# A change to a kernel

A Trainium2 kernel in Tile. Each change is traced through the code before it is run; then its result is given, and at the end why.

## The inputs

From the reference program:

~~~python
kernel_name = 'mk_adj_preln_d4_adj_256_99dc60'
~~~

The reference program's inputs, by name, type and shape:

~~~text
x: float32 [4096, 256]
adj: int32 [4096, 4096]
L0_gnn_positions: float32 [4096, 3]
L0_gnn_curv_feats: float32 [4096, 6]
L0_gnn_W: float32 [256, 256]
L0_gnn_a_l: float32 [8, 32]
L0_gnn_a_r: float32 [8, 32]
L0_gnn_Wc: float32 [8, 6]
L0_gnn_gate: float32 []
L1_gnn_W: float32 [256, 256]
L1_gnn_b_W: float32 [256]
L1_gnn_a_vec: float32 [512]
L1_gnn_b_a: float32 [1]
L2_gnn_W: float32 [256, 256]
L2_gnn_a: float32 [512, 1]
L2_gnn_wtrans: float32 [512, 256]
L3_gnn_W: float32 [4, 64, 256]
L3_gnn_b: float32 [4, 64]
~~~

## The kernel

This version passes the check below. Parts that the changes do not touch are left out, as marked.

~~~python
import math
from contextlib import ExitStack
import concourse.bass as bass
import concourse.tile as tile
from concourse import mybir
from concourse.masks import make_identity
from concourse._compat import with_exitstack
F32 = mybir.dt.float32
BF16 = mybir.dt.bfloat16
I32 = mybir.dt.int32
U32 = mybir.dt.uint32
FP16 = mybir.dt.float16
# ... lines 13 to 18 left out
C = 256
KC = C // P
H0, D0, CF = 8, 32, 6
# ... lines 22 to 30 left out
def gnn_dense(
    ctx: ExitStack,
# ... lines 33 to 56 left out
):
# ... lines 58 to 66 left out
    ctx.enter_context(tc.manual_schedule())
    const = ctx.enter_context(tc.tile_pool(name="const", bufs=1))
    small = ctx.enter_context(tc.tile_pool(name="small", bufs=4))
    xpool = ctx.enter_context(tc.tile_pool(name="xpool", bufs=1))
    dram = ctx.enter_context(tc.tile_pool(name="scratch", bufs=1, space=DRAM))
# ... lines 72 to 83 left out
    def load_w(pool, src, name):
        w = pool.tile([P, KC, src.shape[1]], F32, name=name)
        nc.scalar.dma_start(w, src.rearrange("(k p) f -> p k f", p=P))
        return w
    def load(pool, src, name):
        t = pool.tile(list(src.shape), F32, name=name)
        nc.scalar.dma_start(t, src)
        return t
    def load_row(pool, src, n, name):
        t = pool.tile([n, src.shape[1]], F32, name=name)
        nc.scalar.dma_start(t, bcast_rows(src, n, src.shape[1]))
# ... lines 95 to 146 left out
        waiting = None
# ... lines 148 to 172 left out
        tiles, steps, nmax, den = {}, {}, {}, {}
# ... lines 174 to 205 left out
    with tc.tile_pool(name="l0", bufs=1) as l0:
# ... lines 207 to 255 left out
                ps = l0ps.tile([P, P], BF16, name="pt")
# ... lines 257 to 309 left out
        ) as ps_t, tc.tile_pool(name="l0_o", bufs=1, space=PSUM) as ps_o:
# ... lines 311 to 315 left out
                    a = l0w.tile([P, CH], I32, name="adj")
# ... lines 317 to 396 left out
    with tc.tile_pool(name="l1", bufs=1) as l1:
# ... lines 398 to 432 left out
        ) as ps_t, tc.tile_pool(
# ... lines 434 to 450 left out
    with tc.tile_pool(name="l2", bufs=1) as l2:
# ... lines 452 to 471 left out
        ) as ps_t, tc.tile_pool(
# ... lines 473 to 520 left out
    with tc.tile_pool(name="l3", bufs=1) as l3:
# ... lines 522 to 543 left out
        ) as ps_t, tc.tile_pool(name="l3_o", bufs=2, space=PSUM) as ps_o:
# ... lines 545 to 549 left out
                    now["mask"] = l3w.tile([P, N], BF16, name="mask")
                    nc.vector.tensor_scalar(now["mask"], e, 0.0, None, op0=OP.is_ge)
# ... lines 552 to 586 left out
RG = 4 * P
EC = 9
# ... lines 589 to 602 left out
def gnn_lists(
    ctx: ExitStack,
# ... lines 605 to 628 left out
):
# ... lines 630 to 634 left out
    NH = NB // HB
    SB = P // SEG
    KP = P
# ... lines 638 to 642 left out
    ctx.enter_context(tc.manual_schedule(engines={nc.tensor.engine}))
    const = ctx.enter_context(tc.tile_pool(name="const", bufs=1))
    small = ctx.enter_context(tc.tile_pool(name="small", bufs=4))
    dram = ctx.enter_context(tc.tile_pool(name="scratch", bufs=1, space=DRAM))
    nc.scalar.preload_act_table_set("natural_log_exp_and_others")
    def load(pool, src, name):
        t = pool.tile(list(src.shape), F32, name=name)
        nc.scalar.dma_start(t, src)
        return t
    def load_row(pool, src, n, name):
        t = pool.tile([n, src.shape[1]], F32, name=name)
        nc.scalar.dma_start(t, bcast_rows(src, n, src.shape[1]))
        return t
    def store(dst, src):
        nc.scalar.dma_start(dst, src)
    def store_two(dst, t, src):
        store(dst[(t - 1) * P : (t + 1) * P, :].rearrange("(i p) c -> p i c", p=P), src)
# ... lines 660 to 697 left out
    g_pool = ctx.enter_context(tc.tile_pool(name="g", bufs=G))
    rows12 = [const.tile([P, 2, ROW1], F32, name=f"row12_{i}") for i in range(2)]
    behind = {}
# ... lines 701 to 703 left out
    def centred(work, xt, mv):
# ... lines 705 to 708 left out
        behind["r"] = nc.vector.tensor_scalar(
# ... lines 710 to 722 left out
        pt = bank(ps, "pt")[:, :C].rearrange("p (k c) -> p k c", k=KC)
# ... lines 724 to 742 left out
    def fetch(pool, src, shape, name, dtype=F32, bufs=3):
        a = pool.tile(shape, dtype, name=name, bufs=bufs)
        nc.sync.dma_start(a, src)
# ... lines 746 to 794 left out
    ) as find, tc.tile_pool(name="work0", bufs=2) as work, tc.tile_pool(
# ... lines 796 to 798 left out
    ) as ps_t, tc.tile_pool(name="a_b", bufs=2, space=PSUM) as ps_b, tc.tile_pool(
        name="a_o", bufs=1, space=PSUM
    ) as ps_o:
# ... lines 802 to 815 left out
        same = keep.tile([P, SB], F32, name="same")
# ... lines 817 to 869 left out
        slot = keep.tile([P, KMAX + KX], F32, name="slot")
# ... lines 871 to 879 left out
        at = keep.tile([P, NT], F32, name="at")
# ... lines 881 to 964 left out
                    fill=0.0, base=base, channel_multiplier=step,
                )
        def later_weights():
            nc.scalar.dma_start(w1_s, w1.rearrange("(k p) f -> p k f", p=P))
            nc.scalar.dma_start(w2_s, w2_t.rearrange("(k p) f -> p k f", p=P))
            a1_s = load(keep, a1, "a1_s")
            a2_s = load(keep, a2, "a2_s")
            b1p_s = load(keep, b1_p, "b1p_s")
            ba_s = load_row(keep, ba1, P, "ba_s")
            nc.scalar.dma_start(bias1, bcast_rows(b1, P, C))
            nc.scalar.dma_start(wcat1[:, :, :C], w1_t.rearrange("(k p) f -> p k f", p=P))
            for row in rows12:
                nc.vector.memset(row[:, :, 0:1], 1.0)
            pairs = {}
            for name, a_s in (("1", a1_s), ("2", a2_s)):
                pairs[name] = keep.tile([P, KC, 2], F32, name=f"pair{name}")
                nc.vector.tensor_copy(pairs[name][:, :, 0], a_s[:, KC : 2 * KC])
                nc.vector.tensor_copy(pairs[name][:, :, 1], a_s[:, 0:KC])
            through(wcat1[:, :, C:], w1_s, lambda k: pairs["1"][:, k, :])
            through(wcat2, w2_s, lambda k: pairs["2"][:, k, :])
            a12 = keep.tile([P, KC], F32, name="a12")
            nc.vector.tensor_add(a12, a1_s[:, 0:KC], a1_s[:, KC : 2 * KC])
            nc.vector.tensor_copy(b1_rep, b1p_s[:, :, None].to_broadcast([P, KC, P]))
            ps = bank(ps_t, "pt")[:, :1]
            for k in range(KC):
                nc.tensor.matmul(
                    ps, lhsT=b1_rep[:, k, :], rhs=a12[:, k : k + 1], start=(k == 0), stop=(k == KC - 1)
                )
            nc.vector.tensor_add(cst, ps, ba_s)
        key_t, kps, masks = {}, {}, {}
        def on_dve(r, k):
            return r < 2 and k % 2 == 0
        def piece(r, k):
            a = find.tile([P, PB, RG], I32, name="adj", bufs=5)
            nc.sync.dma_start(a, adj_l[r, k].rearrange("p (b r) -> p b r", r=RG))
            m = masks[r, k] = find.tile([P, PB, RG], BF16, name="mask", bufs=4)
            if on_dve(r, k):
                nc.vector.tensor_scalar(m, a, 0.0, 0.5, op0=OP.is_gt, op1=OP.subtract)
            else:
                nc.scalar.activation(m, a, AF.Sign, bias=minus_half, scale=1.0)
            if k * PB // (RG // P) == r:
                d = bass.AP(
                    tensor=m.tensor, offset=m.offset + k * PB % (RG // P) * P,
                    ap=[m.ap[0], [RG + P, PB], [1, P]],
                )
                nc.vector.tensor_tensor(
                    d, d, off_diag[0 if on_dve(r, k) else 1][:, None, :].to_broadcast([P, PB, P]),
                    op=OP.min,
                )
        def pack(r, k):
            if k % 2 == 0:
                return
            for b in range((k - 1) * PB, (k + 1) * PB):
                h, at = divmod(b, HB)
                q, j = divmod(at, KP // CT)
                if at == 0:
                    kps[h] = bank(ps_k, "kps")
                    nc.tensor.matmul(kps[h][:KP, :RG], lhsT=lift_b, rhs=ones_b, start=True, stop=False)
                k_b, i = divmod(b, PB)
                nc.tensor.matmul(
                    kps[h][j * CT : (j + 1) * CT, :RG], lhsT=enc[0 if on_dve(r, k_b) else 1][:, q, :],
                    rhs=masks[r, k_b][:, i, :], start=False, stop=(at >= HB - KP // CT),
                )
            del masks[r, k - 1], masks[r, k]
            if (k + 1) * PB % HB == 0:
                h = k * PB // HB
                ps = kps.pop(h)[:KP, :RG]
                some = find.tile([P, RG], F32, name="some", bufs=1)
                nc.scalar.activation(some[:KP], ps, AF.Sign)
                key_t[r, h] = find.tile([P, RG], F32, name="key_t", bufs=2 * NH)
                nc.vector.scalar_tensor_tensor(
                    key_t[r, h][:KP], some[:KP], seg_of[:KP, h : h + 1], ps, op0=OP.mult, op1=OP.add
                )
        def rank(t):
            r, i = divmod(t, RG // P)
            src = bank(ps_t, "pt")[:, : NH * KP]
            for h in range(NH):
                nc.tensor.transpose(
                    src[:, h * KP : (h + 1) * KP], key_t[r, h][:KP, i * P : (i + 1) * P], ident[:KP, :KP]
                )
# ... lines 1045 to 1051 stand in the diff
        of0 = [{} for _ in range(NT)]
        rstd0 = {}
        def norm0(t):
            q, i = divmod(t, 4)
            if i == 0:
                rstd0[q] = (
                    find.tile([P, 4, 2], F32, name="mv0"), find.tile([P, 4], F32, name="rstd0", bufs=3)
                )
            mv, rstd = rstd0[q]
            xt = find.tile([P, C], F32, name="xt", bufs=4)
            nc.sync.dma_start(xt, tile_rows(x_in, t))
            of0[t]["r"] = centred(find, xt, mv[:, i, :])
            if i == 3:
                inverse(rstd, mv[:, :, 1])
        def turn0(t):
            of0[t]["hT"] = transposed(find, ps_t, of0[t].pop("r"))
        def rows0(t):
            rstd = rstd0[t // 4][1][:, t % 4 : t % 4 + 1]
            pp = times(ps_t, of0[t].pop("hT"), wcat0, C + 2 * H0)
            row = find.tile([P, ROW0], F32, name="row0", bufs=3)
            nc.scalar.activation(row[:, : C + H0], pp[:, : C + H0], AF.Copy, scale=rstd)
            nc.scalar.activation(own0[:, t, 0, :H0], pp[:, C + H0 :], AF.Copy, scale=rstd)
            nc.gpsimd.tensor_copy(row[:, C + H0 :], cv[:, t, :])
            store(tile_rows(table0, t), row)
            if t % 4 == 3:
                split(*(own0[:, t - 3 : t + 1, i] for i in range(3)))
        def decode(key, cols, rest):
            t, n = key.shape[1:]
            def tmp(name, dtype=I32):
                return find.tile([P, t * n], dtype, name=f"{name}{n}", tag=f"{name}{n}", bufs=1)
            k_i, seg, top_i, bits = tmp("k_i"), tmp("seg"), tmp("top"), tmp("bits", F32)
            left = tmp("left", F32)
            nc.vector.tensor_copy(k_i.rearrange("p (t k) -> p t k", k=n), key)
            nc.vector.tensor_scalar(
                seg, k_i, SEG, 4, op0=OP.logical_shift_right, op1=OP.logical_shift_left
            )
            nc.vector.tensor_scalar(bits.bitcast(I32), k_i, (1 << SEG) - 1, None, op0=OP.bitwise_and)
            nc.vector.tensor_copy(bits, bits.bitcast(I32))
            nc.vector.tensor_scalar(top_i, bits.bitcast(I32), 23, None, op0=OP.logical_shift_right)
            nc.vector.scalar_tensor_tensor(
                cols, seg.rearrange("p (t k) -> p t k", k=n), -126.0,
                top_i.rearrange("p (t k) -> p t k", k=n), op0=OP.add, op1=OP.add,
            )
            nc.vector.tensor_scalar(top_i, top_i, 23, None, op0=OP.logical_shift_left)
            nc.vector.tensor_sub(bits, bits, top_i.bitcast(F32))
            nc.vector.tensor_sub(
                left.rearrange("p (t k) -> p t k", k=n), key,
                top_i.bitcast(F32).rearrange("p (t k) -> p t k", k=n),
            )
            nc.vector.scalar_tensor_tensor(
                rest, bits.rearrange("p (t k) -> p t k", k=n), 0.0,
                left.rearrange("p (t k) -> p t k", k=n), op0=OP.is_gt, op1=OP.mult,
            )
        lists = {}
        def fails(s, value, bound, op=OP.is_gt):
            nc.vector.scalar_tensor_tensor(bad[:, s], value, bound, bad[:, s], op0=op, op1=OP.add)
        def columns(q, n):
            s = slice(q, q + n)
            K = KMAX + KX
            def tmp(name, *shape):
                return find.tile([P, GT, *shape], F32, name=name, bufs=1)[:, :n]
            cols, rest = tmp("cols", K), tmp("rest", KMAX)
            decode(keys[:, s, :], cols[:, :, :KMAX], rest)
            for i in range(n):
                nc.vector.max(out=more[:, q + i, :], in_=rest[:, i, :])
            more_i = find.tile([P, GT, 8], I32, name="more_i", bufs=1)[:, :n]
            bit_i = find.tile([P, GT, 8, SEG], I32, name="bit_i", bufs=1)[:, :n]
            other = tmp("other", 8, SEG)
            nc.vector.tensor_copy(more_i, more[:, s, :])
            nc.vector.tensor_tensor(
                bit_i, more_i[:, :, :, None].to_broadcast([P, n, 8, SEG]),
                powers[:, None, None, :].to_broadcast([P, n, 8, SEG]), op=OP.bitwise_and,
            )
            nc.vector.tensor_scalar(
                more_i, more_i, SEG, 4, op0=OP.logical_shift_right, op1=OP.logical_shift_left
            )
            nc.vector.tensor_tensor(
                other, more_i[:, :, :, None].to_broadcast([P, n, 8, SEG]),
                col_no[:, None, None, :].to_broadcast([P, n, 8, SEG]), op=OP.add,
            )
            nc.vector.scalar_tensor_tensor(
                other, bit_i, 0.0, other, op0=OP.is_gt, op1=OP.mult
            )
            for i in range(n):
                nc.vector.max(out=cols[:, i, KMAX:], in_=other[:, i].rearrange("p k s -> p (k s)"))
            fails(s, cols[:, :, K - 1], 0.0)
            is_ = find.tile([P, GT, 2, K], F32, name="is_", bufs=1)[:, :n]
            for i, bound in enumerate((0.0, float(NE))):
                nc.vector.tensor_scalar(is_[:, :, i, :], cols, bound, None, op0=OP.is_gt)
            all_, lasts = tmp("all_", 2), find.tile([P, GT, 2], F32, name="lasts")[:, :n]
            nc.vector.tensor_reduce(all_, is_, AX.X, OP.add)
            nc.vector.tensor_reduce(lasts, is_[:, :, :, :KMAX], AX.X, OP.add)
            nc.vector.tensor_sub(degree[:, s, 0], all_[:, :, 0], all_[:, :, 1])
            nc.any.tensor_copy(degree[:, s, 1], all_[:, :, 1])
            both = find.tile([P, GT, 2, K], FP16, name="both")[:, :n]
            nc.vector.tensor_scalar(
                both[:, :, 1, :], cols, float(-MID), FRACTION, op0=OP.add, op1=OP.mult
            )
            lists[q] = (is_, lasts, both)
        def places(q, n):
            s = slice(q, q + n)
            K = KMAX + KX
            is_, lasts, both = lists.pop(q)
            ps = bank(ps_t, "pt")[:, : 4 * n].rearrange("p (a t) -> p a t", a=4)
            nc.tensor.matmul(ps[:, 0, :], lhsT=below, rhs=degree[:, s, 0], start=True, stop=True)
            nc.tensor.matmul(ps[:, 1, :], lhsT=up_to, rhs=degree[:, s, 1], start=True, stop=True)
            for i in range(2):
                nc.tensor.matmul(ps[:, 2 + i, :], lhsT=ones, rhs=degree[:, s, i], start=True, stop=True)
            def tmp(name, *shape):
                return find.tile([P, GT, *shape], F32, name=name, bufs=1)[:, :n]
            end, first, step = tmp("end"), tmp("first", 2), tmp("step", 2)
            nc.vector.tensor_scalar(end, ps[:, 3, :], -1.0, float(HALF), op0=OP.mult, op1=OP.add)
            nc.vector.tensor_scalar(
                end, end, float(LATE * P - HALF), second, op0=OP.min, op1=OP.mult
            )
            nc.vector.scalar_tensor_tensor(
                at[:, s], ps[:, 0, :], room, end, op0=OP.add, op1=OP.add
            )
            nc.vector.tensor_scalar(at_late[:, s], ps[:, 1, :], float(HALF), None, op0=OP.add)
            nc.scalar.copy(of_tile[:, s, :], ps[:, 2:, :].rearrange("p a t -> p t a"))
            for i, a in enumerate((at, at_late)):
                nc.vector.scalar_tensor_tensor(
                    minus[:, s, i], a[:, s], -2.0, degree[:, s, i], op0=OP.mult, op1=OP.subtract
                )
            nc.vector.tensor_sub(first[:, :, 0], at[:, s], lasts[:, :, 1])
            nc.vector.tensor_sub(step[:, :, 0], at_late[:, s], first[:, :, 0])
            nc.vector.tensor_sub(step[:, :, 1], lasts[:, :, 0], degree[:, s, 1])
            nc.vector.tensor_add(first[:, :, 1], at[:, s], step[:, :, 1])
            nc.vector.tensor_sub(step[:, :, 1], at_late[:, s], first[:, :, 1])
            nc.vector.tensor_add(step[:, :, 1], step[:, :, 1], lasts[:, :, 1])
            place_, late = tmp("place_", K), is_[:, :, 1, :]
            for i, (a, b) in enumerate(((0, KMAX), (KMAX, K))):
                shape = [P, n, b - a]
                nc.vector.tensor_tensor(
                    late[:, :, a:b], late[:, :, a:b], step[:, :, i : i + 1].to_broadcast(shape),
                    op=OP.mult,
                )
                nc.vector.tensor_tensor(
                    place_[:, :, a:b], first[:, :, i : i + 1].to_broadcast(shape),
# ... lines 1191 to 1201 stand in the diff
                return find.tile([P, NT], F32, name=name, bufs=1)
            fails(every, keys[:, :, KMAX - 1], 0.0)
            fails(every, more[:, :, 7], 0.0)
            fails(every, at, from_, OP.is_lt)
            fails(every, at_late, floor, OP.is_lt)
            end, over, any_ = tmp("end_"), tmp("over"), tmp("any_")
            nc.vector.tensor_add(end, at, degree[:, :, 0])
            fails(every, end, to)
            fails(every, of_tile[:, :, 0], float(LATE * P))
            nc.vector.tensor_add(over, of_tile[:, :, 0], of_tile[:, :, 1])
            fails(every, over, float(EC * P))
            nc.vector.tensor_add(any_, degree[:, :, 0], degree[:, :, 1])
            nc.vector.tensor_add(any_, any_, loop)
            fails(every, any_, 0.5, OP.is_lt)
        def mark(t):
            st = of0[t]["st"] = find.tile([P, EC * P], BF16, name="st", bufs=7)
            marked(find, t, st)
        def find_edges(t):
            st, both = of0[t]["st"], of0[t].pop("list")
            K = KMAX + KX
            pe = bank(ps_t, "pt")[:, : EC * K].rearrange("p (c k) -> p c k", c=EC)
            nc.tensor.matmul(pe, lhsT=ident_b, rhs=edge, start=True, stop=False)
            for c in range(EC):
                for i in range(2):
                    nc.tensor.matmul(
                        pe[:, c, :], lhsT=st[:, c * P : (c + 1) * P], rhs=both[:, i, :],
                        start=False, stop=(c == EC - 1 and i == 1),
                    )
            near = find.tile([P, EC, K], F32, name="near", bufs=1)
            nc.scalar.activation(near, pe, AF.Abs, bias=half_less, scale=1.0)
            to_col = find.tile([P, EC], F32, name="to_col")
            nc.vector.tensor_reduce(to_col, near, AX.X, OP.min)
            nc.vector.scalar_tensor_tensor(
                to_col, to_col, 1.0 / FRACTION, last_col, op0=OP.mult, op1=OP.min
            )
            nc.vector.tensor_scalar(nbr[:, t, :], to_col, -1.0, 0.0, op0=OP.add, op1=OP.max)
        def begin0(t):
            of0[t]["x"] = fetch(work, tile_rows(x_in, t), [P, C], "x", bufs=4)
            of0[t]["g"] = gather_early(t, table0, ROW0, g_pool)
        def begin0_late(t):
            gather_late(t, of0[t]["g"], table0, ROW0)
        V0 = H0 + CF
        def before0(t):
            st = of0[t].pop("st")
            b = of0[t]["b"] = bank(ps_b, "pb")
            pe = b[:, : (EC + 1) * V0].rearrange("p (c k) -> p c k", c=EC + 1)
            for c in range(EC + 1):
                for i in range(3):
                    lhs = ident_b if c == SELF else st[:, c * P : (c + 1) * P]
                    nc.tensor.matmul(
                        pe[:, c, :], lhsT=lhs, rhs=upper(own0[:, t, i, :]), start=(i == 0),
                        stop=(i == 2 and c < SELF),
                    )
            nc.tensor.matmul(
                pe[:, SELF, :], lhsT=ident_b, rhs=noloop[:, t : t + 1].to_broadcast([P, V0]),
                start=False, stop=True,
            )
            s = of0[t]["s"] = work.tile([P, EC, P], F32, name="s_f")
            for a, b in ((0, 8), (8, EC)):
                pt = bank(ps_t, "pt", BF16)[:, : (b - a) * P].rearrange("p (c r) -> p c r", r=P)
                for c in range(a, b):
                    nc.tensor.transpose(pt[:, c - a, :], st[:, c * P : (c + 1) * P], ident_b)
                nc.scalar.copy(s[:, a:b, :], pt)
        def score0(t):
# ... lines 1266 to 1272 stand in the diff
        def turn_d(t):
            pd = of0[t]["b"][: EC * CF, 160 : 160 + P]
            nc.tensor.transpose(pd, of0[t].pop("d").rearrange("p c f -> p (c f)"), ident)
            d_t = of0[t]["d_t"] = work.tile([EC * CF, P], F32, name="d_t")
            nc.scalar.activation(d_t, pd, AF.Abs)
        def curve(t):
            pc = of0[t]["b"][:, 288 : 288 + EC * H0]
            nc.tensor.matmul(
                pc, lhsT=of0[t].pop("d_t"), rhs=wc_b.rearrange("p c h -> p (c h)"), start=True, stop=True
            )
        def weigh0(t):
            g, e, b = of0[t]["g"], of0[t].pop("e"), of0[t].pop("b")
            K = EC + 1
            pc = b[:, 288 : 288 + EC * H0].rearrange("p (c h) -> p c h", h=H0)
            nc.vector.tensor_add(e[:, :EC, :], e[:, :EC, :], pc)
            w = b[:, 400 : 400 + K * H0].rearrange("p (k h) -> p k h", h=H0)
            nc.scalar.activation(w, e, AF.Exp)
            nc.scalar.activation(g[:, :, C : C + H0], e, AF.Exp)
            gh = heads(g[:, :, :C], H0)
            nc.vector.tensor_mul(gh, gh, w[:, :, :, None].to_broadcast([P, K, H0, D0]))
        def attend0(t):
            g, s_f = of0[t].pop("g"), of0[t].pop("s")
            o = of0[t]["o"] = bank(ps_o, "o")[:, : C + H0]
            summed(o, s_f, g, C + H0, [(ident, g[:, SELF, : C + H0])])
        def finish0(t):
            o, x = of0[t].pop("o"), of0[t].pop("x")
            nc.vector.reciprocal(inv[0][:, t, :], o[:, C:])
            y = work.tile([P, H0, D0], F32, name="y")
            nc.vector.tensor_mul(
                y, o[:, :C].rearrange("p (h d) -> p h d", h=H0),
                inv[0][:, t, :, None].to_broadcast([P, H0, D0]),
            )
            nc.vector.tensor_add(x, x, y.rearrange("p h d -> p (h d)"))
            of0[t]["r"], of0[t]["rstd"] = normed(work, x)
            store(tile_rows(xs[0], t), x)
        def turn1(t):
            of0[t]["hT"] = transposed(work, ps_t, of0[t].pop("r"))
        def rows1(t):
            rstd = of0[t].pop("rstd")
            pp = times(ps_t, of0[t].pop("hT"), wcat1, C + 2)
            row = rows12[t // 2 % len(rows12)][:, t % 2, :]
            nc.scalar.activation(row[:, 1:], pp[:, : C + 1], AF.Copy, scale=rstd)
            nc.scalar.activation(own[0][:, t, 0:1], pp[:, C + 1 :], AF.Identity, bias=cst, scale=rstd)
            if t % 2:
                store_two(table1, t, rows12[t // 2 % len(rows12)])
            if t % 4 == 3:
                split_own(own[0], t, 4)
        plan = []
# ... lines 1321 to 1330 stand in the diff
        put(70, later_weights)
        for r in range(NR):
            for k in range(per_r):
                put(at_piece(r * per_r + k), piece, r, k)
                put(at_piece(r * per_r + k) + 2.5, pack, r, k)
        for t in range(NT):
            put(7 + t // 4 * 4 * T_ROWS, norm0, t)
            put(13 + t * T_ROWS, turn0, t)
            put(15.5 + t * T_ROWS, rows0, t)
        groups = [(q, GT) for q in range(0, NT, GT)]
        found = {}
        for q, n in groups:
            for t in range(q, q + n):
                last = at_piece((t // (RG // P) + 1) * per_r - 1) + 7 + 2.5 * (t % (RG // P))
                put(last, rank, t)
            put(last + 1, columns, q, n)
            put(last + 19, places, q, n)
            for t in range(q, q + n):
                found[t] = last + 23
        first = 17 + NE // P * T_ROWS
        begun = {}
        for t in range(NT):
            begun[t] = max(found[t] + 8, begun[t - 1] + T_TILE if t else first)
            when = max(found[t] + 1.5 * (t % 4), begun[t] - AHEAD)
# ... lines 1355 to 1361 stand in the diff
            put(w - 9 + 0, score0, t)
            put(w - 7.8 + 0, turn_d, t)
            put(w + 2, curve, t)
            put(w + 3, weigh0, t)
            put(w + 15, attend0, t)
            put(w + 20, finish0, t)
            put(w + 24.6, turn1, t)
            put(w + 27, rows1, t)
# ... lines 1370 to 1375 stand in the diff
        name="l_s", bufs=1, space=PSUM
    ) as ps_s, tc.tile_pool(name="l_m", bufs=1, space=PSUM) as ps_m:
        total_s = kept.tile([P, C + K3], F32, name="total_s")
        w3_s = kept.tile([P, KC, C], F32, name="w3_s")
        nc.scalar.dma_start(w3_s, w3_t.rearrange("(k p) f -> p k f", p=P))
        wt_s = kept.tile([P, 2 * KC, C], F32, name="wt_s")
        nc.scalar.dma_start(wt_s, wtrans.rearrange("(k p) f -> p k f", p=P))
        b3_s = kept.tile([P, C], F32, name="b3_s")
        nc.scalar.dma_start(b3_s, bcast_rows(b3, P, C))
        def s_chunks(st):
            pt = ps_s.tile([P, EC + 7, P], BF16, name="s_ps")[:, :EC, :]
            for c in range(EC):
                nc.tensor.transpose(pt[:, c, :], st[:, c * P : (c + 1) * P], ident_b)
            return pt
        XT = min(NT, 4)
        def rows_of_x(a, t):
            return a[t * P : (t + XT) * P, :].rearrange("(i p) c -> p i c", p=P)
        def weights():
            return work.tile([P, 2 * (HC + 2) * P], F32, name="sw")
        late_rows = kept.tile([P, LB, 3, ROW1], BF16, name="late_rows")
        col_late = kept.tile([P, NT], F32, name="col_late")
        late_no = kept.tile([P, LB], F32, name="late_no")
        def in_parts(parts, row, rest):
            nc.scalar.copy(parts[0], row)
            nc.vector.tensor_sub(rest, row, parts[0])
            nc.scalar.copy(parts[1], rest)
            nc.vector.tensor_sub(parts[2], rest, parts[1])
        def keep_late(rows, width):
            for b in range(0, LB, 2):
                n = min(LB, b + 2) - b
                row = rows[b // 2 - (LB + 1) // 2][:, 2 - n :, :]
                rest = work.tile([P, 2, ROW1], F32, name="rest", bufs=1)[:, :n, :width]
                in_parts([late_rows[:, b : b + n, i, :width] for i in range(3)], row, rest)
        def go_to(t, to):
            pm = bank(ps_e, "pe")[:, :P]
            nc.tensor.matmul(
                pm, lhsT=col_late[:, t : t + 1].to_broadcast([P, P]), rhs=ident, start=True, stop=True
            )
            nc.vector.tensor_tensor(
                to.rearrange("p (b e) -> p b e", b=LB), pm[:, None, :].to_broadcast([P, LB, P]),
                late_no[:, :, None].to_broadcast([P, LB, P]), op=OP.is_equal,
            )
        def expanded(t, of, width, pool, name):
            to = of.pop("to")
            ps = bank(pool, name)[:, :width]
            for b in range(LB):
                for i in range(3):
                    nc.tensor.matmul(
                        ps, lhsT=to[:, b * P : (b + 1) * P], rhs=late_rows[:, b, i, :width],
                        start=(b == 0 and i == 0), stop=(b == LB - 1 and i == 2),
                    )
            nc.scalar.copy(of["g"][:, LATE, :width], ps)
        def store_x(dst, t, of):
            if t % XT == XT - 1:
                store(rows_of_x(dst, t + 1 - XT), of.pop("all_x"))
        def run(table, width, x_of, steps, first=False, expand=False):
            of = [{} for _ in range(NT)]
            whole = (EC + LB) * P if first or expand else EC * P
            def loads(t):
                two = t // 2 * 2
                if t == two:
                    of[t]["sts"] = work.tile([P, 2, (EC + LB) * P], BF16, name="st", bufs=4)
                    if not first:
                        nc.sync.dma_start(of[t]["sts"][:, :, :whole], rows_of[t // 2][:, :, :whole])
                both = of[two]["sts"][:, t - two, :]
                st, of[t]["to"] = both[:, : EC * P], both[:, EC * P :]
                of[t]["st"] = st
                if first:
                    marked(work, t, st)
                    go_to(t, of[t]["to"])
                    if t > two:
                        store(rows_of[t // 2], of[two]["sts"])
                four = t // XT * XT
                if t == four:
                    of[t]["xs"] = fetch(work, rows_of_x(x_of, t), [P, XT, C], "x")
                of[t]["x"] = of[four]["xs"][:, t - four, :]
                of[t]["all_x"] = of[four]["xs"]
            def begin(t):
                of[t]["g"] = gather_early(t, table, width, g_pool)
            def begin_late(t):
# ... lines 1456 to 1474 left out
        def scores(g, a):
            s = work.tile([P, EC + 1], F32, name="s")
            with ExitStack() as queue:
                for step in behind.values():
                    queue.enter_context(tc.issue_after(step.ins))
# ... lines 1480 to 1484 left out
        ) as ps_t, tc.tile_pool(name="l1_e", bufs=1, space=PSUM) as ps_e:
# ... lines 1486 to 1555 left out
        ) as ps_t:
# ... lines 1557 to 1599 left out
            def signed2(t, of):
# ... lines 1601 to 1604 left out
                behind["scale"] = nc.vector.tensor_scalar(
# ... lines 1606 to 1853 left out
~~~

## The check

Each version is built for the chip and then run in the instruction-level simulator with its race detector on. The run must end, and the outputs must be finite and agree with the reference within bounds. A version can fail by a data race, a semaphore race, a deadlock, NaN or inf, wrong values, a read of memory that it has not written, or a refusal by the build. The simulator fills memory that was never written with NaN and refuses most reads of bytes that still belong to an earlier tile. Tile gives a tile its slot at its first write; tiles of one tag take their slots in the order in which the code first writes them, while other ready work may be reordered; a deadlock over slots is found when the kernel is built.

## Change 1, to the kernel above

~~~diff
--- before.py
+++ after.py
@@ -1045,7 +1045,7 @@
             left = find.tile([P, NH * KP], F32, name="left", bufs=1)
             for a in range(0, KMAX, 8):
                 best = keys[:, t, a : a + 8]
-                nc.vector.max(out=best, in_=src)
+                behind["lists"] = nc.vector.max(out=best, in_=src)
                 if a + 8 < KMAX:
                     nc.vector.match_replace(out=left, in_to_replace=best, in_values=src, imm_value=-1.0)
                     src = left
@@ -1191,11 +1191,12 @@
                     slot[:, None, a:b].to_broadcast(shape), op=OP.add,
                 )
             nc.vector.tensor_add(place_, place_, late)
-            nc.vector.scalar_tensor_tensor(
+            last = nc.vector.scalar_tensor_tensor(
                 both[:, :, 0, :], is_[:, :, 0, :], float(FAR), place_, op0=OP.mult, op1=OP.add
             )
             for i in range(n):
                 of0[q + i]["list"] = both[:, i]
+            behind["lists"] = last
         def fits():
             every = slice(0, NT)
             def tmp(name):
@@ -1266,7 +1267,10 @@
             g = of0[t]["g"]
             pe = of0[t]["b"][:, : (EC + 1) * V0].rearrange("p (c k) -> p c k", c=EC + 1)
             d = of0[t]["d"] = work.tile([P, EC, CF], F32, name="d")
-            nc.vector.tensor_sub(d, g[:, :EC, C + H0 :], pe[:, :EC, H0:])
+            with ExitStack() as queue:
+                if "lists" in behind:
+                    queue.enter_context(tc.issue_after(behind["lists"].ins))
+                nc.vector.tensor_sub(d, g[:, :EC, C + H0 :], pe[:, :EC, H0:])
             e = of0[t]["e"] = work.tile([P, EC + 1, H0], F32, name="e")
             nc.vector.tensor_add(e, g[:, :, C : C + H0], pe[:, :, :H0])
             nc.vector.scalar_tensor_tensor(e, e, 0.2, e, op0=OP.mult, op1=OP.max)
@@ -1321,10 +1325,10 @@
         def put(when, f, *a):
             plan.append((when, len(plan), f, a))
         per_r = NB // PB
-        T_PIECE, T_LATER, FIRST = 2.5, 2.5, 36
+        T_PIECE = 2.9
         T_ROWS, T_TILE, AHEAD = 2.3, 11.5, 40
         def at_piece(i):
-            return 8 + T_PIECE * min(i, FIRST) + T_LATER * max(i - FIRST, 0)
+            return 8 + T_PIECE * i
         put(0, constants)
         put(9, lambda: through(wcat0[:, :, C:], w0_s, lambda k: am[:, k, :]))
         put(20, constants_of_lists)
@@ -1355,7 +1359,7 @@
             put(when, mark, t)
             put(when + 4, find_edges, t)
         for t in range(NT):
-            w = begun[t] + 22
+            w = max(begun[t] + 22, begun[0] + 38 + 6 * t)
             put(begun[t], begin0, t)
             put(max(begun[t] + 0.1, begun[0] + 12), begin0_late, t)
             put(w - 10, before0, t)
@@ -1370,6 +1374,7 @@
         put(found[NT - 1] + 20, fits)
         for _, _, f, a in sorted(plan, key=lambda p: p[:2]):
             f(*a)
+        behind.pop("lists")
         bad_1 = const.tile([P, 1], F32, name="bad_1")
         nc.vector.tensor_reduce(bad_1, bad, AX.X, OP.add)
     with tc.tile_pool(name="work", bufs=2) as work, tc.tile_pool(name="kept", bufs=1) as kept, tc.tile_pool(
~~~

### Trace

**1. Hunks in order.**
- `rank`: `behind["lists"]` records the `vector.max` over `keys`. No new buffer.
- `places`: the final write of `both[:, :, 0, :]` is also recorded there.
- `score0`: the `tensor_sub` writing `d` goes inside `tc.issue_after(...)`.
- Plan: piece pitch is 2.9 instead of 2.5.
- `w = max(begun[t] + 22, begun[0] + 38 + 6 * t)`. This moves `before0`, `score0`, `turn_d`, `curve`, `weigh0`, `attend0`, `finish0`, `turn1` and `rows1`, but not `begin0`, `mark` or `find_edges`. Tags concerned include `pb`, `pt`, `s_f`, `o`, `g`, `x` and `st`.
- `behind.pop("lists")` runs after the plan.

**2. The `behind` entry.** Does it reach `scores`, which walks `behind.values()`? The pop follows the plan loop, and `rank` has set the key by then, so the pop finds it and later phases do not see it. `last` inside `places` is a local of that function and does not overwrite the plan's `last`.

**3. The added edge.** Both ends are VectorE instructions, and the recorded one is always traced before the `tensor_sub`. It adds order without removing a wait, so it opens no data race. A cycle would need the recorded instruction to depend on something traced after `score0`. Its printed operands (`keys`, `src`, `both`, `is_`, `place_`) come from earlier puts. No printed line closes a cycle here.

**4. New times.** Let B = `begun[0]`. `RG // P` is 4, so tiles 0 to 3 share one row group. Their `found` values differ by at most 7.5 (2.5 × 3), less than the 11.5 steps of `begun`. Hence `begun` is B, B+11.5, B+23, B+34.5.
- t=0: max(B+22, B+38) = B+38.
- t=1: max(B+33.5, B+44) = B+44.
- t=2: max(B+45, B+50) = B+50.
- t=3: max(B+56.5, B+56) = B+56.5.
- From there the old rule governs, about B+68 for t=4.

TensorE is held to code order by `manual_schedule(engines={nc.tensor.engine})`, so these times fix its sequence.

**5. Tag `pb`, two slots.** `before0(2)` on TensorE takes the slot of b(0), which `curve(0)`, also TensorE, still uses. Which comes first? `before0(2)` is at 50−10 = B+40 and `curve(0)` at 38+2 = B+40. The sort key is `(when, len(plan))`, and t=0 was put first, so `curve(0)` wins an exact tie. A rounding difference is possible only where B+38 and B+50 straddle a power of two, and B cannot be formed from the printed lines. `before0(3)` at B+46.5 follows `curve(1)` at B+46. The remaining user, `weigh0`, is on VectorE and ScalarE and can still run ahead. In exact arithmetic this tag survives.

**6. Tags `x` and `g`.** `begin0(4)` at about B+46 asks for a fifth `x` while `finish0(0)` is at B+58. The waiting fetch is on the sync queue, and nothing on TensorE before `attend0(0)` at B+53 needs x(4) or g(4). `turn_d(4)`, about B+60, is the first that does. TensorE can therefore reach the releasing instruction. The value of `G` is left out.

**7. Tag `st`, seven slots.** `find_edges(7)` is no earlier than `begun[7]`−36, at least B+44.5, after `before0(0)` at B+28, the last user of st(0). For t=1 the pair is at least B+56 against B+34. This closes.

**8. Tag `s_f`.** The tile is `work.tile([P, EC, P], F32, name="s_f")` with no `bufs`, in a pool opened with `bufs=2`. It is written by `nc.scalar.copy(s[:, a:b, :], pt)` in `before0` and last read by the TensorE matmuls of `attend0` through `summed(o, s_f, ...)`. So s_f(2) gets a slot only after `attend0(0)`.
- Old: `before0(2)` at B+35, `attend0(0)` at B+37; `before0(3)` at B+46.5, past it.
- New: `before0(2)` at B+40, `before0(3)` at B+46.5, `attend0(0)` at B+53, `attend0(1)` at B+59.

Both `before0(2)` and `before0(3)` now stand ahead of `attend0(0)` on TensorE.

**9. What that holds in PSUM.** Each `before0` transposes into two `pt` banks: chunks 0 to 7 (8 × 128 × 2 B = 2048 B, a full bank) and chunk 8. Each bank is released only by its `scalar.copy` into `s_f`. For t=2 both copies wait for `attend0(0)`, so two banks stay held. `before0(3)` needs two more, whose copies wait for `attend0(1)`. Four `pt` banks are thus held before TensorE may pass to `attend0(0)`.

**10. How many `pt` banks can exist?** The count for `ps_t` is left out, but it is bounded. The Trainium skill's PSUM page gives 8 banks per partition. `ps_b` takes 2, `ps_o` 1 and `ps_k` at least 1, leaving at most 4. With 3 or fewer, `before0(3)` stops TensorE outright: its transpose waits for a bank, the bank for a ScalarE copy, the copy for an `s_f` slot, and the slot for `attend0(0)` behind that same transpose. ScalarE reordering cannot help, since the missing item is a slot.

**11. The case of exactly 4.** A fifth `pt` between B+40 and B+53 is then needed. `find_edges` takes one per tile. With `per_r` = 16, row group 1 is found 46.4 later. For `GT` = 4, `found[7]` is B−8+46.4 = B+38.4, `mark(7)` is at B+42.9 and `find_edges(7)` at B+46.9, after `before0(3)` and before `attend0(0)`. That use would block too. The values of `per_r` and `GT` are left out, so this case is likely, not proved.

**12. Remaining tags.** `o` has one slot: `attend0(1)` at B+59 follows `finish0(0)` at B+58, and its readers are not TensorE work. `row0`, `xt` and `mv0` keep their old order.

**13. Weighing.** Arithmetic and operands are unchanged, and the new edge looks harmless. The fault met first is the slot cycle `before0(3)` → `pt` → copy → `s_f` → `attend0(0)`, fixed by TensorE's code order. It is certain for `ps_t` of 3 or fewer and likely at 4. The build's slot allocation is expected to report a deadlock.

Verdict before the run: it deadlocks (chance of passing: 14 in 100).

### Result

The version deadlocked.

~~~text
DeadlockException: Deadlock detected!
Tile x_2089 (needed by I-2090, InstDMACopy from kernel.py::745) is waiting for a slot of tag 'x' (without tag= or offset=, a tile's tag is its name) of pool 'work0' (bufs=4); all of that tag's slots are held by x_1446, x_1544, x_1671, x_1860.
Tile s_f_1958 (needed by I-1968, InstTensorCopy from kernel.py::1265) is waiting for a slot of tag 's_f' (without tag= or offset=, a tile's tag is its name) of pool 'work0' (bufs=2); all of that tag's slots are held by s_f_1750, s_f_1818.
Tile mask_2257 (needed by I-2258, InstActivation from kernel.py::1004) is waiting for a slot of tag 'mask' (without tag= or offset=, a tile's tag is its name) of pool 'find' (bufs=4); all of that tag's slots are held by mask_2060, mask_2198, mask_2218, mask_2238.
Tile g_2513 (needed by I-2541, InstDMACopy from kernel.py::774) is waiting for a slot of tag 'g' (without tag= or offset=, a tile's tag is its name) of pool 'g' (bufs=6); all of that tag's slots are held by g_1448, g_1546, g_1673, g_1862, g_2091, g_2270.
Tile adj_2603 (needed by I-2604, InstDMACopy from kernel.py::999) is waiting for a slot of tag 'adj' (without tag= or offset=, a tile's tag is its name) of pool 'find' (bufs=5); all of that tag's slots are held by adj_2255, adj_2360, adj_2400, adj_2477, adj_2501.
Tile pt_2163 (needed by I-2164, InstMatmult from kernel.py::1264) is waiting for a slot of tag 'pt' (without tag= or offset=, a tile's tag is its name) of pool 'a_t' (bufs=3); all of that tag's slots are held by pt_1959, pt_1969, pt_2153.
If the tiles on a line above must be live at the same time, raise bufs= for their tag or give some of them another tag.
  line 1856, in kernel: with tile.TileContext(nc) as tc:
~~~

## Why change 1 failed

Another version passed the same check. Against the failing version:

~~~diff
--- before.py
+++ after.py
@@ -1268,7 +1268,7 @@
             pe = of0[t]["b"][:, : (EC + 1) * V0].rearrange("p (c k) -> p c k", c=EC + 1)
             d = of0[t]["d"] = work.tile([P, EC, CF], F32, name="d")
             with ExitStack() as queue:
-                if "lists" in behind:
+                if t < 4:
                     queue.enter_context(tc.issue_after(behind["lists"].ins))
                 nc.vector.tensor_sub(d, g[:, :EC, C + H0 :], pe[:, :EC, H0:])
             e = of0[t]["e"] = work.tile([P, EC + 1, H0], F32, name="e")
@@ -1325,10 +1325,10 @@
         def put(when, f, *a):
             plan.append((when, len(plan), f, a))
         per_r = NB // PB
-        T_PIECE = 2.9
+        T_PIECE, T_LATER, FIRST = 2.5, 2.5, 36
         T_ROWS, T_TILE, AHEAD = 2.3, 11.5, 40
         def at_piece(i):
-            return 8 + T_PIECE * i
+            return 8 + T_PIECE * min(i, FIRST) + T_LATER * max(i - FIRST, 0)
         put(0, constants)
         put(9, lambda: through(wcat0[:, :, C:], w0_s, lambda k: am[:, k, :]))
         put(20, constants_of_lists)
@@ -1359,7 +1359,7 @@
             put(when, mark, t)
             put(when + 4, find_edges, t)
         for t in range(NT):
-            w = max(begun[t] + 22, begun[0] + 38 + 6 * t)
+            w = begun[t] + 22
             put(begun[t], begin0, t)
             put(max(begun[t] + 0.1, begun[0] + 12), begin0_late, t)
             put(w - 10, before0, t)
~~~

The message reports a slot cycle around `s_f`. In `work0` the tag has two slots. They are held by `s_f_1750` and `s_f_1818`, likely tiles 0 and 1, and are freed only after the matmuls of `attend0`.

The changed `w = max(begun[t] + 22, begun[0] + 38 + 6 * t)` puts `before0(2)` at B+40 and `before0(3)` at B+46.5, with B for `begun[0]`. `attend0(0)` moves from B+37 to B+53, and TensorE keeps code order under `manual_schedule`. So `before0(2)` fills `pt_1959` and `pt_1969`, and the copy I-1968 waits for `s_f_1958`. `before0(3)` fills `pt_2153`, the third and last `pt` slot. Its second, `pt_2163`, is wanted by I-2164 and never comes free, and `attend0(0)` stands behind I-2164. The ids fit this: eight transposes and a copy separate 1959 from 1969, and 2153 from 2163. The `x`, `g`, `mask` and `adj` lines likely follow from it.

The repair `w = begun[t] + 22` cures it. Its diff also restores the piece pitch and limits the `issue_after` edge to `t < 4`; neither changes the times below relative to B, and the edge stays for the tiles in the cycle. `before0(2)` at B+35 still precedes `attend0(0)` at B+37, but `before0(3)` comes after. The earlier passing kernel was protected by the same order. The deciding rules are the code's fixed TensorE order and slot counts; `bufs=3` for `a_t` comes from the message.

On a chip. The build stops while the instructions are being ordered, so no program exists and nothing reaches a chip.

The trace in hindsight. The forecast was right. Steps 8 to 10 decided it: two `s_f` slots, two `pt` tiles per `before0`, both `before0(2)` and `before0(3)` ahead of `attend0(0)`. Step 10 rested on a bound, "at most 4", because the count was left out; the message gives three, so its case "3 or fewer" holds and step 11, which assumed `per_r` and `GT`, is not needed. The message also settles step 5: `pb` is in no waiting line and `before0(2)` went on to its transposes. The `x` line, with `x_2089` waiting, is the wait of step 6 and not the root.

To carry over. When a change delays only the later stages of a software-pipelined plan, list in code order the in-order engine's first writes and last reads for each tag. Check that stages which take shared PSUM slots whose evacuation waits for a slot freed later on that same engine leave enough of those PSUM slots for the engine to reach the instruction that frees it.
